# A change to a kernel

A Trainium2 kernel in raw Bass for eight cores. Each change is traced through the code before it is run; then its result is given, and at the end why.

## The inputs

From the reference program:

~~~python
kernel_name = 'mk_seq_postln_d1_jaxref_r8_28b925'
_drawn_inputs = setup_inputs
def setup_inputs(seed: int=0):
    np.random.seed(seed)
    _w = jnp.asarray
    def _L0_attn_setup():
        import math
        import jax, jax.numpy as jnp
        import numpy as np
        B, T, C, H = (8, 128, 128, 16)
        HD = C // H
        key = jax.random.key(seed)
        ks = jax.random.split(key, 7)
        return {'x': jax.random.normal(ks[0], (B, T, C), dtype=jnp.float32), 'Wattn': jax.random.normal(ks[1], (C, 3 * C), dtype=jnp.float32) * 0.02, 'battn': jax.random.normal(ks[2], (3 * C,), dtype=jnp.float32) * 0.02, 'Wproj': jax.random.normal(ks[3], (C, C), dtype=jnp.float32) * 0.02, 'bproj': jax.random.normal(ks[4], (C,), dtype=jnp.float32) * 0.02, 'embk': jax.random.normal(ks[5], (T, HD), dtype=jnp.float32) * 0.02, 'embv': jax.random.normal(ks[6], (T, HD), dtype=jnp.float32) * 0.02}
    _L0_attn_in = _L0_attn_setup()
    def _L0_ffn_setup():
        import jax, jax.numpy as jnp
        import numpy as np
        B, S, H, I, E_ROUTED, TOP_K = (8, 256, 128, 256, 8, 2)
        def _expert(x, Wg, Wu, Wd):
            return jax.nn.silu(x @ Wg.T) * (x @ Wu.T) @ Wd.T
        key = jax.random.key(seed)
        ks = jax.random.split(key, 9)
        s = 0.02
        return {'x': jax.random.normal(ks[0], (B, S, H), dtype=jnp.float32), 'Wg_s': jax.random.normal(ks[1], (I, H), dtype=jnp.float32) * s, 'Wu_s': jax.random.normal(ks[2], (I, H), dtype=jnp.float32) * s, 'Wd_s': jax.random.normal(ks[3], (H, I), dtype=jnp.float32) * s, 'Wg': jax.random.normal(ks[4], (E_ROUTED, I, H), dtype=jnp.float32) * s, 'Wu': jax.random.normal(ks[5], (E_ROUTED, I, H), dtype=jnp.float32) * s, 'Wd': jax.random.normal(ks[6], (E_ROUTED, H, I), dtype=jnp.float32) * s, 'Wr': jax.random.normal(ks[7], (E_ROUTED, H), dtype=jnp.float32) * s, 'rb': jnp.zeros((E_ROUTED,), dtype=jnp.float32)}
    _L0_ffn_in = _L0_ffn_setup()
    _d = {'L0_attn_x': _L0_attn_in['x'], 'L0_attn_Wattn': _L0_attn_in['Wattn'], 'L0_attn_battn': _L0_attn_in['battn'], 'L0_attn_Wproj': _L0_attn_in['Wproj'], 'L0_attn_bproj': _L0_attn_in['bproj'], 'L0_attn_embk': _L0_attn_in['embk'], 'L0_attn_embv': _L0_attn_in['embv'], 'L0_ffn_Wg_s': _L0_ffn_in['Wg_s'], 'L0_ffn_Wu_s': _L0_ffn_in['Wu_s'], 'L0_ffn_Wd_s': _L0_ffn_in['Wd_s'], 'L0_ffn_Wg': _L0_ffn_in['Wg'], 'L0_ffn_Wu': _L0_ffn_in['Wu'], 'L0_ffn_Wd': _L0_ffn_in['Wd'], 'L0_ffn_Wr': _L0_ffn_in['Wr'], 'L0_ffn_rb': _L0_ffn_in['rb']}
    _x0 = _d['L0_attn_x']
    _d['L0_attn_x'] = jax.random.normal(jax.random.fold_in(jax.random.key(seed), 1), (16, 256, 128), dtype=_x0.dtype)
    del _x0
    return _d
def setup_inputs(seed=0):
    import zlib
    import numpy as np
    out = dict(_drawn_inputs(seed))
    spreads = {'L0_ffn_rb': (0.0, 0.8)}
    factors = {'L0_attn_Wattn': 7.242,
     'L0_attn_battn': 8.0,
     'L0_attn_Wproj': 6.179,
     'L0_attn_bproj': 2.747,
     'L0_attn_embk': 8.0,
     'L0_attn_embv': 8.0,
     'L0_ffn_Wg_s': 6.703,
     'L0_ffn_Wu_s': 6.509,
     'L0_ffn_Wd_s': 6.449,
     'L0_ffn_Wg': 8.0,
     'L0_ffn_Wu': 8.0,
     'L0_ffn_Wd': 8.0,
     'L0_ffn_Wr': 8.0}
    for name, (base, spread) in spreads.items():
        noise = np.random.default_rng([zlib.crc32(name.encode()), seed]).standard_normal(out[name].shape)
        drawn = base * np.exp(spread * noise) if base else spread * noise
        out[name] = jnp.asarray(drawn.astype(out[name].dtype))
    for name, factor in factors.items():
        out[name] = (out[name] * factor).astype(out[name].dtype)
    return out
~~~

## The kernel

This version passes the check below. Parts that the changes do not touch are left out, as marked.

~~~python
from contextlib import ExitStack
import concourse.bass as bass
from concourse import mybir
ALU = mybir.AluOpType
ACT = mybir.ActivationFunctionType
AX = mybir.AxisListType
F32 = mybir.dt.float32
F16 = mybir.dt.float16
BF16 = mybir.dt.bfloat16
I32 = mybir.dt.int32
CORES = 8
P = 128
# ... lines 13 to 28 left out
def layer_norm_step(nc, dve, chain, base, src, src_ready, w, step):
    if step > 1:
        dve.wait_ge(chain, base + w.before(step))
# ... lines 32 to 39 left out
    elif step == 2:
        nc.vector.tensor_scalar(w.half, w.mean_var[:, :, 1], EPS, 0.5, ALU.add, ALU.mult).then_inc(chain, 1)
    elif step == 3:
        nc.vector.tensor_scalar(w.root.bitcast(I32), w.half.bitcast(I32), -0.5, w.ROOT_BITS, ALU.mult,
                                ALU.add).then_inc(chain, 1)
    elif step == 4:
        nc.vector.tensor_tensor(w.prod, w.half, w.root, ALU.mult).then_inc(chain, 1)
    elif step == 5:
        nc.vector.tensor_tensor(w.square, w.prod, w.root, ALU.mult).then_inc(chain, 1)
    elif step == 6:
        nc.vector.scalar_tensor_tensor(out=w.square, in0=w.square, scalar=-5.0 / 3.0, in1=w.square, op0=ALU.add,
                                       op1=ALU.mult).then_inc(chain, 1)
    elif step == 7:
        for to in (w.root, w.prod):
            nc.vector.scalar_tensor_tensor(out=to, in0=w.square, scalar=1.25, in1=to, op0=ALU.add,
                                           op1=ALU.mult).then_inc(chain, 1)
    elif step == 8:
        nc.vector.tensor_tensor(w.square, w.prod, w.root, ALU.mult).then_inc(chain, 1)
        nc.vector.tensor_scalar(w.half, w.root, -1.5 ** 3, None, ALU.mult).then_inc(chain, 1)
    elif step == 9:
        nc.vector.scalar_tensor_tensor(out=w.root, in0=w.square, scalar=-2.0 / 3.0, in1=w.half, op0=ALU.add,
                                       op1=ALU.mult).then_inc(chain, 1)
def layer_norm_apply(nc, dve, root_ready, value, dst, src, w, done):
    dve.wait_ge(root_ready, value)
    for i in range(w.rows):
        nc.vector.tensor_scalar(dst[:, i, :], src[:, i, :], w.mean_var[:, i, 0:1], w.root[:, i:i + 1], ALU.subtract,
                                ALU.mult).then_inc(done, 1)
def attention_and_experts(nc, x, first, Wkv, xT1, bv, Wp, bp, ekrows, evrows, Wup, Wdn, WrT, rb,
                          ident_in, masks_in, quad_mask_in, seld_in, causal_in, tri_in, out):
    B, T, C = x.shape
    D = C // H
    REL = T - P
    G = T // 8
    PAIRS = G // 2
    SCALE = 1.0 / float(D) ** 0.5
    QUADS = H // 4
    E1, I = Wup.shape[2], Wup.shape[3]
    E = E1 - 1
    TILES = B * T // P
    CH = T // P
# ... lines 80 to 86 stand in the diff
    assert B == 2 and C == P and T == 2 * P and D == 8 and I == 2 * P
    ctx = ExitStack()
    with ctx:
        def sem(name):
            return ctx.enter_context(nc.semaphore(name))
        def sb(name, shape, dt):
            return ctx.enter_context(nc.sbuf_tensor(name, shape, dt))
        xTh = sb("xTh", [P, TILES * P], F16)
        xTl = sb("xTl", [P, TILES * P], F16)
# ... lines 96 to 99 left out
        wrh = sb("wrh", [P, E], F16)
        wrl = sb("wrl", [P, E], F16)
        rb_bc = sb("rb_bc", [P, E], F32)
        tri = sb("tri", [P, E, E], F32)
# ... lines 104 to 106 left out
        sums = [sb(f"sums{n}", [P, G], F32) for n in range(B)]
        sums_turned = [sb(f"sums_turned{n}", [G, P], F32) for n in range(B)]
# ... lines 109 to 111 left out
        ln = [LayerNorm(sb, f"ln{n}", CH) for n in range(B)]
        ln2 = [LayerNorm(sb, f"ln2_{c}", CH) for c in range(B)]
# ... lines 114 to 120 stand in the diff
        rank = sb("rank", [P, CH, E], F32)
        weight = [sb(f"weight{c}", [P, CH, E1], F32) for c in range(B)]
        w32 = sb("w32", [P, 2, E1 * I], F32)
        wr32 = sb("wr32", [P, E], F32)
        first_in = sb("first_in", [P, T + C + 2], F32)
        wkv = sb("wkv", [P, 2 * C], F32)
        wq, wk, wv = first_in[:, T:T + C], wkv[:, 0:C], wkv[:, C:2 * C]
        bqk_col = first_in[:, T + C:T + C + 2]
        bks_col = sb("bks_col", [P, 1], F32)
        bv_bc = sb("bv_bc", [P, C], F32)
        bp_bc = sb("bp_bc", [P, C], F32)
        masks = sb("masks", [P, 2, P], F16)
        quad_mask = sb("quad_mask", [P, 32], F16)
        seld = sb("seld", [P, 8 * D], F16)
        causal_sel = sb("causal_sel", [P, P + 32], BF16)
# ... lines 136 to 142 stand in the diff
        xTb = [first_in[:, 0:T], sb("xTb1", [P, T], F32)]
        xb = [sb(f"xb{m}", [P, 2, C], F32) for m in range(B)]
        qs = [sb(f"qs{m}", [P, 2, T], F16) for m in range(B)]
        qbd = sb("qbd", [P, 2, G, P], F16)
        quads = sb("quads", [P, QUADS * (G * 32 + 2 * T)], F16)
        q_quad = quads[:, 0:QUADS * G * 32].rearrange("p (q g c) -> p q g c", q=QUADS, g=G)
        q_spread, k_spread = (quads[:, at:at + QUADS * T].rearrange("p (q t) -> p q t", q=QUADS)
# ... lines 150 to 157 stand in the diff
        WB = [P * (g // (G // 2) + 1) for g in range(G)]
        PB = [sum(WB[:g]) for g in range(G)]
        prob = sb("prob", [P, sum(WB)], F32)
        pt0 = sb("pt0", [P, G * P], F32)
        pt1 = sb("pt1", [P, G * P // 2], F32)
        z1 = sb("z1", [P, H // 4, T], F32)
        z2 = sb("z2", [P, H, 4, 16], F32)
        S = [ctx.enter_context(nc.psum_tensor(f"S{i}", [P, 512], F32)) for i in range(4)]
        TB = [ctx.enter_context(nc.psum_tensor(f"TB{i}", [P, 512], F32)) for i in range(3)]
        XB = ctx.enter_context(nc.psum_tensor("XB", [P, 512], F32))
        by_unit = qbd[:, :, :, :].rearrange("p a g c -> p (a g c)").bitcast(F32)
        acc = [by_unit[:, TOK * c:TOK * (c + 1)].rearrange("p (i c) -> p i c", i=CH) for c in range(0, 2)]
        res = [by_unit[:, TOK * c:TOK * (c + 1)].rearrange("p (i c) -> p i c", i=CH) for c in range(2, 4)]
        sg = [by_unit[:, TOK * i:TOK * (i + 1)] for i in range(4, 4 + HELD)]
        hid = [by_unit[:, TOK * i:TOK * (i + 1)] for i in range(4 + HELD, 4 + 2 * HELD)]
        hidh, hidl = ([quads[:, TOK * i:TOK * (i + 1)] for i in range(at, at + KEPT)] for at in (0, KEPT))
# ... lines 174 to 192 left out
        wkv_in = sem("wkv_in")
        bv_in = sem("bv_in")
        bp_in = sem("bp_in")
        masks_ready = sem("masks_ready")
# ... lines 197 to 200 left out
        ek_in = sem("ek_in")
# ... lines 202 to 207 left out
        warm_ready = sem("warm_ready")
        prob_zeroed = sem("prob_zeroed")
# ... lines 210 to 215 stand in the diff
        q_ready = sem("q_ready")
        k_ready = sem("k_ready")
# ... lines 218 to 232 stand in the diff
        q_spread_in = sem("q_spread_in")
        k_spread_in = sem("k_spread_in")
# ... lines 235 to 238 left out
        q2_done = sem("q2_done")
# ... lines 240 to 257 left out
        x1_done = sem("x1_done")
# ... lines 259 to 268 left out
        gate_done = sem("gate_done")
        rank_chain = sem("rank_chain")
# ... lines 271 to 279 left out
        eps_ready = sem("eps_ready")
# ... lines 281 to 285 left out
        ORDER = [15, 14, 13, 12, 11, 10, 1, 0, 9, 8, 3, 2, 7, 6, 5, 4]
# ... lines 287 to 289 left out
        GROUPS = [(28, 1), (28, 0), (24, 1), (24, 0), (20, 1), (20, 0), (0, 0), (16, 1), (16, 0), (4, 0), (12, 0),
# ... lines 291 to 294 left out
        BY_DVE = [[2, 4, 7, 9], [1, 3, 4, 5, 7, 9, 10]]
        BY_ACT = [[i for i in range(NG) if i not in by_dve] for by_dve in BY_DVE]
# ... lines 297 to 299 left out
        GP = G // 4
        PIECES = [3, 2, 0, 1]
        PIECE_AT = [0, 4, 6, 12]
# ... lines 303 to 308 left out
        def y_ready_wait(eng, n, i):
            eng.wait_ge(y_ready, n * len(Y_ORDER) + Y_ORDER.index(i) + 1)
        def y_out_wait(eng, n, i):
            if i in Y_ACT:
                eng.wait_ge(y_out_a, n * len(Y_ACT) + Y_ACT.index(i) + 1)
            else:
                eng.wait_ge(y_out_v, n * len(Y_DVE) + Y_DVE.index(i) + 1)
        def group_out_wait(eng, n, g):
            done, by = (tr_out_a, BY_ACT) if g in BY_ACT[n] else (tr_out_v, BY_DVE)
            eng.wait_ge(done, sum(map(len, by[:n])) + count(g, by[n]))
# ... lines 319 to 323 left out
        def by_head(part, g0, groups):
            return (qbd[:, part, g0:g0 + groups, :].rearrange("p g (h t) -> p g h t", h=H),
                    qs[0][:, part, 8 * g0:8 * (g0 + groups)].rearrange("p (g t) -> p g t", t=8).unsqueeze(2)
                    .broadcast_to([P, groups, H, 8]),
                    masks[:, 0, :].rearrange("p (h t) -> p h t", h=H).unsqueeze(1).broadcast_to([P, groups, H, 8]))
# ... lines 329 to 338 left out
        def _(sp):
            def spill_q(m):
                sp.wait_ge(qlo_done, m + 1)
                for a in range(2):
                    sp.dma_start(qd[m][a].rearrange("d h t -> h d t"),
                                 qs[m][:, a, 0:qd[m].shape[3]]).then_inc(q_spill[m], 16)
            def spread_q(m):
                sp.wait_ge(q_spill[m], 32)
                src = qd[m].rearrange("a d h t -> (a d) (h t)")
                sp.dma_start(q2rep[m][:, :, :].rearrange("p h t -> p (h t)"),
                             src.unsqueeze(1).broadcast_to([2 * D, 8, src.shape[1]])).then_inc(q2rep_in[m], 16)
# ... lines 350 to 368 left out
            def spread_rden(n):
                sp.wait_ge(rden_spill[n], 16)
                sp.dma_start(rden[n][:, :], rdend[n].unsqueeze(0).broadcast_to([D, H, T])).then_inc(y1_back[n], 16)
            def spill_y2(n):
                y_out_wait(sp, n, 2)
                y_out_wait(sp, n, 3)
                for quad in range(4):
                    at = slice(32 * quad, 32 * quad + 32)
                    sp.dma_start(y2d[n][quad, 0:32 * Z2_ROW].rearrange("(p f) -> p f", p=32),
                                 z2[at, :, :, :].rearrange("p h w j -> p (h w j)")).then_inc(y2_spill[n][quad // 2], 16)
# ... lines 379 to 381 left out
                    sp.dma_start(yT2[n][:, P * half:P * half + P].rearrange("p (w j) -> p w j", j=16),
                                 own_windows(n, half)).then_inc(y2_back[n], 16)
# ... lines 384 to 392 stand in the diff
            sp.dma_start(bv_bc[:, :], bv.partition_broadcast(P)).then_inc(bv_in, 16)
            sp.dma_start(ident[:, :], ident_in).then_inc(ident_ready, 16)
# ... lines 395 to 397 left out
            spill_quads(0, (qlo_done, 2), qs[1], q_quad_spill)
            spill_q(1)
            spill_quads(1, (klo_done, 2), ks[1], k_quad_spill)
# ... lines 401 to 424 left out
            for c in range(B):
                sp.wait_ge(fin_done, (c + 1) * CH)
                sp.dma_start(o[:, c * CH:c * CH + CH, :], res[c][:, :, :]).then_inc(stored, 16)
            sp.wait_ge(stored, 16 * B)
        @block.gpsimd
        def _(pool):
            for base, width in ((0, P), (PB[G // 2], 2 * P)):
                by_group = prob[:, base:base + G // 2 * width].rearrange("p (g w) -> p g w", w=width)
# ... lines 433 to 448 stand in the diff
                                        bp_bc[:, :].unsqueeze(1).broadcast_to([P, 2, C]), ALU.add).then_inc(xpb_done, 1)
            def low_half(i, hi, lo):
                pool.wait_ge(w32_in, 16 * (i + 1))
                nc.gpsimd.tensor_tensor(lo, w32[:, i % 2, :], hi, ALU.subtract).then_inc(w_lo_done, 1)
            def load_weights(i, src):
# ... lines 454 to 471 stand in the diff
                    pool.dma_start(wuph[:, w, :, :].rearrange("p e i -> p (e i)"),
# ... lines 473 to 477 left out
            pool.wait_ge(ev_in, 16)
# ... lines 479 to 484 stand in the diff
            pool.wait_ge(router_in, 3 * 16)
# ... lines 486 to 488 left out
            nc.gpsimd.tensor_tensor(wrl[:, :], wr32[:, :], wrh[:, :], ALU.subtract).then_inc(wr_done, 1)
# ... lines 490 to 493 left out
            pool.dma_start(wdnh[:, :, :, :].rearrange("p e a c -> p (e a c)"),
# ... lines 495 to 500 stand in the diff
                pool.wait_ge(hi_done, n + 1)
                nc.gpsimd.tensor_tensor(hidl[n % KEPT][:, :], hid[n % HELD][:, :], hidh[n % KEPT][:, :],
                                        ALU.subtract).then_inc(lo_done, 1)
# ... lines 504 to 506 left out
        def _(pe):
# ... lines 508 to 510 left out
            def project_q(m, bank_):
# ... lines 512 to 518 stand in the diff
                    last = nc.tensor.matmul(bank_[:, C * i:C * i + C], xTb[m][:, P * i:P * i + P], wv, start=True,
                                            stop=True)
                last.then_inc(v_ready, 1)
# ... lines 522 to 544 stand in the diff
            def by_token_wait(n, o):
                if n == 0 and o in (0, 2, 4, 8):
                    pe.wait_ge(sel_done, (0, 2, 4, 8).index(o) + 1)
                if o in PIECE_AT:
                    i = PIECE_AT.index(o)
                    if n or i >= 2:
                        pe.wait_ge(q2_done, 2 + i + 1 if n else i - 1)
            def scores(n, o):
# ... lines 553 to 556 left out
                elif n and o < 2:
                    pe.wait_ge(exp_done, n * PAIRS - 1 + o)
                elif n:
# ... lines 560 to 564 left out
                if n == 0:
# ... lines 566 to 570 left out
                    if o == 0:
                        pe.wait_ge(klo_done, n + 1)
# ... lines 573 to 575 left out
                else:
                    for a in range(2):
                        for quad in range(QUADS):
                            at = slice(32 * quad, 32 * quad + 32)
# ... lines 580 to 597 left out
            def turn(n, i):
                g0, blk = GROUPS[i]
                done = 1 + max(ORDER.index(g0 // 2), ORDER.index(g0 // 2 + 1))
                pe.wait_ge(exp_done, n * PAIRS + done)
# ... lines 602 to 607 left out
                for j in range(4):
                    at = PB[g0 + j] + P * blk
# ... lines 610 to 628 left out
            def relative(n, i, blk):
# ... lines 630 to 635 left out
                for jj in range(8):
                    j = 8 * (i - 2) + jj
                    for half in range(blk, 2):
                        for u in range(2):
                            w = slice(4 * u, 4 * u + 4)
                            at = 64 * half + 32 * u
# ... lines 642 to 648 left out
            def turn_sums(n):
                pe.wait_ge(rden_done, n + 1)
                nc.tensor.transpose(TB[2][0:G, 0:P], sums[n][:, :], ident[:, :]).then_inc(sums_ready, 1)
# ... lines 652 to 663 left out
            def turn_rows(n):
                pe.wait_ge(x1_done, 2 * n + 2)
# ... lines 666 to 668 left out
            def router(c):
                pe.wait_ge(xl_done, c + 1)
                pe.wait_ge(wr_done, 2)
                for t in range(c * CH, c * CH + CH):
                    o = LG[:, E * t:E * t + E]
                    xh, xl = xTh[:, P * t:P * t + P], xTl[:, P * t:P * t + P]
                    nc.tensor.matmul(o, xh, wrh[:, :], start=(t == c * CH), stop=False, skip_group_check=True)
# ... lines 676 to 680 left out
            project_q(0, XB[:, 0:T])
            project_k(0, S[3][:, 0:T])
            project_v(0, S[2])
            keep_warm(6)
            pe.wait_ge(seld_ready, 16)
            select(0)
            pe.wait_ge(qlo_done, 1)
# ... lines 688 to 694 stand in the diff
                if o == 2:
                    select(2)
# ... lines 697 to 757 left out
            def down(n):
# ... lines 759 to 761 left out
                elif n >= 2:
                    pe.wait_ge(acc_done, (n - 1 if n < B * E1 - 1 else n - 3) * CH)
# ... lines 764 to 780 left out
            for c in range(B):
                for e in range(E1):
# ... lines 783 to 789 left out
                    if c == 0 and e == PROJECT_AT:
                        project_out(1)
                    if c == 0 and e == TURN_AT:
# ... lines 793 to 796 left out
        def _(act):
            def bias_q(m):
                act.wait_ge(q_ready, m + 1)
# ... lines 800 to 813 stand in the diff
                if n and o in (0, 12):
                    act.wait_ge(tr_ready, n * NG - (2 if o == 0 else 0))
                W2 = 16 * (j + 1)
                for a in range(2):
                    g = 2 * j + a
                    last = nc.scalar.activation(prob[:, PB[g]:PB[g] + W2], bank(o, n)[:, 256 * a:256 * a + W2],
                                                ACT.Exp, bias=nmax[:, g:g + 1], accum_out=sums[n][:, g:g + 1])
                last.then_inc(exp_done, 1)
            def turned(n, i):
                g0, blk = GROUPS[i]
                act.wait_ge(tr_ready, n * NG + i + 1)
                dst = pt1[:, P * (g0 - G // 2):P * (g0 - G // 2) + 512] if blk else pt0[:, P * g0:P * g0 + 512]
# ... lines 826 to 840 left out
            def take_sums(n):
                act.wait_ge(sums_ready, n + 1)
                nc.scalar.activation(sums_turned[n][:, :], TB[2][0:G, 0:P], ACT.Copy).then_inc(sums_out, 1)
            def rows_hi(n):
                act.wait_ge(xturn_ready, n + 1)
# ... lines 846 to 853 stand in the diff
            bias_q(0)
            act.wait_ge(bks_ready, 1)
            bias_k(0, S[3][:, 0:T])
            bias_q(1)
            bias_k(1, XB[:, T:2 * T])
            act.wait_ge(prob_zeroed, 4)
            for n in range(B):
# ... lines 861 to 866 left out
                    if SLOT[n][i] is None:
                        turned(n, i)
# ... lines 869 to 874 stand in the diff
                    rows_hi(0)
                take_y(n, 2)
            def silu(n):
# ... lines 878 to 880 left out
                nc.scalar.activation(sg[n % HELD][:, :], GU[n % HELD][:, 0:TOK], ACT.Silu).then_inc(silu_done, 1)
# ... lines 882 to 886 left out
            for c in range(B):
                for n in range(c * UNITS, (c + 1) * UNITS):
                    silu(n)
                    if n == 2 * TURN_AT:
# ... lines 891 to 896 left out
            act.wait_ge(eps_ready, 1)
            nc.scalar.activation(root_warm[:, :], eps_col[:, :], ACT.Sqrt)
            act.wait_ge(ln2_chain, ln2[0].count() + ln2[1].before(2))
# ... lines 900 to 917 stand in the diff
                for quad in range(first_quad, first_quad + 2):
                    nc.vector.tensor_tensor(*by_quad_head(quad), ALU.mult).then_inc(quad_v, 1)
            def q_by_token(m, p):
                dve.wait_ge(q2rep_in[m], 16)
                nc.vector.tensor_tensor(*by_token(m, p), ALU.mult).then_inc(q2_done, 1)
            def take_selected(s):
                g = G - 4 * (s + 1)
                dve.wait_ge(sel_ready, s + 1)
                nc.vector.tensor_tensor(q2[0][:, g:g + 4, :], SEL[s][:, :].rearrange("p (g c) -> p g c", g=4),
                                        masks[:, 1, :].unsqueeze(1).broadcast_to([P, 4, P]), ALU.mult).then_inc(sel_done, 1)
            def maxima(n, o):
# ... lines 929 to 931 left out
                nc.vector.tensor_reduce(nmax[:, 2 * j:2 * j + 2],
                                        bank(o, n)[:, :].rearrange("p (a w) -> p a w", a=2)[:, :, 0:W2],
                                        AX.X, ALU.max, negate=True).then_inc(max_done, 1)
            def turned(n, i):
                g0, blk = GROUPS[i]
# ... lines 937 to 955 left out
            def normalise(n):
                dve.wait_ge(y1_back[n], 32)
                dve.wait_ge(y2_back[n], 32)
                nc.vector.tensor_tensor(yT2[n][:, :], yT1[n][:, :], yT2[n][:, :], ALU.add).then_inc(ysum_done, 1)
                dve.wait_ge(ysum_done, n + 1)
                nc.vector.tensor_tensor(yT1[n][:, :], yT2[n][:, :], rden[n][:, :], ALU.mult).then_inc(yT_done, 1)
            def first_norm_step(n, step):
                if step == 0:
                    dve.wait_ge(proj_ready, n + 1)
                    dve.wait_ge(xpb_done, n + 1)
                    nc.vector.tensor_tensor(xpb[n][:, :, :], rows, xpb[n][:, :, :], ALU.add).then_inc(residual_done, 1)
# ... lines 967 to 971 left out
            def rows_lo(n):
                dve.wait_ge(xh_done, n + 1)
                nc.vector.tensor_tensor(xTl[:, n * T:n * T + T], XB[:, 0:T], xTh[:, n * T:n * T + T],
                                        ALU.subtract).then_inc(xl_done, 1)
            def add_bias(c):
                dve.wait_ge(logit_ready, c + 1)
                nc.vector.tensor_tensor(logit[:, c * CH:c * CH + CH, :],
                                        LG[:, E * CH * c:E * CH * (c + 1)].rearrange("p (t e) -> p t e", e=E),
                                        rb_bc[:, :].unsqueeze(1).broadcast_to([P, CH, E]), ALU.add).then_inc(logit_done, 1)
# ... lines 981 to 983 left out
            nc.vector.memset(eps_col[:, :], EPS).then_inc(eps_ready, 1)
            nc.vector.memset(nmax[:, :], 0.0).then_inc(nmax_ready, 1)
            for m in range(B):
                nc.vector.memset(v1[m][:, :, :, D:32], 0.0).then_inc(v_rest_ready, 1)
# ... lines 988 to 1001 stand in the diff
            take_v(0, S[2])
# ... lines 1003 to 1014 stand in the diff
                if o == 15:
                    q_by_token(1, PIECES[0])
# ... lines 1017 to 1019 left out
            invert(0)
            maxima(1, 0)
# ... lines 1022 to 1034 stand in the diff
            for i in BY_DVE[1]:
                if SLOT[1][i] is None:
# ... lines 1037 to 1039 left out
            for step in range(LayerNorm.STEPS + 2):
                first_norm_step(0, step)
# ... lines 1042 to 1044 left out
            def hidden(n):
# ... lines 1046 to 1048 left out
                nc.vector.tensor_tensor(hid[n % HELD][:, :], sg[n % HELD][:, :], GU[n % HELD][:, TOK:2 * TOK],
                                        ALU.mult).then_inc(hid_done, 1)
            def add(n):
                c, e = n // E1, n % E1
                dve.wait_ge(down_ready, n + 1)
                if e == 0:
                    dve.wait_ge(rank_chain, (c + 1) * RANK)
                    dve.wait_ge(ones_done, 2)
                    dve.wait_ge(x1_done, 2 * c + 2)
                for i in range(CH):
                    if e:
                        dve.wait_ge(acc_done, (n - 1) * CH + i + 1)
                    nc.vector.scalar_tensor_tensor(out=acc[c][:, i, :], in0=down_bank(n)[:, P * i:P * i + P],
                                                   scalar=weight[c][:, i, e:e + 1], in1=acc[c][:, i, :],
                                                   op0=ALU.mult, op1=ALU.add).then_inc(acc_done, 1)
            def rank_step(c, step):
                mine = gate[:, c * CH:c * CH + CH, :].unsqueeze(3).broadcast_to([P, CH, E, E])
# ... lines 1066 to 1090 stand in the diff
                if step < LayerNorm.STEPS:
                    layer_norm_step(nc, dve, ln2_chain, c * ln2[0].count(), acc[c],
                                    lambda i: (acc_done, (c + 1) * SUMS - CH + i + 1), ln2[c], step)
                else:
                    layer_norm_apply(nc, dve, ln2_chain, (c + 1) * ln2[0].count(), res[c], acc[c], ln2[c], fin_done)
            def between(n, slot):
                c, e = n // E1, n % E1
                at = 3 * e + slot
                if at == 1:
                    add_bias(c)
# ... lines 1101 to 1107 stand in the diff
                        for step in range(2 * first, min(2 * first + 2, LayerNorm.STEPS + 2)):
                            first_norm_step(1, step)
                    if at == 3 * TURN_AT:
                        rows_lo(1)
                if c == 1:
                    first = at - (3 * (LAG - 1) + 1)
                    if 0 <= first <= LayerNorm.STEPS:
                        finish_step(0, first)
            for c in range(B):
                for e in range(E1):
# ... lines 1118 to 1120 left out
                    if n >= LAG and not c * E1 <= n < c * (E1 + FLUSH):
                        add(n - LAG)
# ... lines 1123 to 1125 left out
                for n in range((c + 1) * E1 - LAG, (c + 1) * E1 - LAG + (FLUSH, LAG)[c]):
                    add(n)
            for step in range(2):
                finish_step(1, step)
# ... lines 1130 to 1136 stand in the diff
            for name, (shape, dtype) in inputs.items()}
    out = nc.dram_tensor("out_0", inputs["x"][0], F32, kind="ExternalOutput").ap()
    attention_and_experts(nc, *args.values(), out)
    return nc
def kernel(L0_attn_x, L0_attn_Wattn, L0_attn_battn, L0_attn_Wproj, L0_attn_bproj, L0_attn_embk,
# ... lines 1142 to 1148 left out
    B, T, C = x.shape
    mine = B // CORES
    E = L0_ffn_Wr.shape[0]
# ... lines 1152 to 1164 left out
    by_head = (p[None, :] // 8 == p[:, None] // 8)
    by_token = (p[None, :] % 8 == p[:, None] % 8)
    masks = np.concatenate([by_head, by_token], 1).astype(np.float16)
# ... lines 1168 to 1184 left out
    for core in range(CORES):
# ... lines 1186 to 1192 left out
~~~

## The check

Each version is built for the chip and then run in the instruction-level simulator with its race detector on. The run must end, and the outputs must be finite and agree with the reference within bounds. A version can fail by a data race, a semaphore race, a deadlock, NaN or inf, wrong values, a read of memory that it has not written, or a refusal by the build. The simulator fills memory that was never written with NaN and refuses most reads of bytes that still belong to an earlier tile.

## Change 1, to the kernel above

~~~diff
--- before.py
+++ after.py
@@ -80,7 +80,7 @@
     TOK = T
     UNITS = 2 * E1
     SUMS = E1 * CH
-    RANK = 7
+    RANK = 8
     LAG, KEPT = 4, 10
     HELD = 5
     FLUSH = 1
@@ -114,7 +114,9 @@
         eps_col = sb("eps_col", [P, 1], F32)
         std = sb("std", [P, CH], F32)
         root_warm = sb("root_warm", [P, 1], F32)
+        silu_warm = sb("silu_warm", [P, 1], F32)
         logit = sb("logit", [P, TILES, E], F32)
+        half_turn = sb("half_turn", [P, TILES, E], F32)
         gate = sb("gate", [P, TILES, E], F32)
         gt = sb("gt", [P, CH, E, E], F32)
         eq = sb("eq", [P, CH, E, E], F32)
@@ -136,7 +138,6 @@
         warm = sb("warm", [P, P], BF16)
         ESW = T + 8
         ek32 = sb("ek32", [P, ESW], F32)
-        ekd = sb("ekd", [P, ESW], F32)
         ekh = sb("ekh", [P, ESW], F16)
         ekl = sb("ekl", [P, ESW], F16)
         evw = sb("evw", [P, 2, 16, 8, D], F32)
@@ -150,8 +151,6 @@
                               for at in (QUADS * G * 32, QUADS * (G * 32 + T)))
         q2rep = [sb("q2rep0", [P, H, T // 2], F16), sb("q2rep1", [P, H, T], F16)]
         q2 = [sb(f"q2_{m}", [P, G, P], F16) for m in range(B)]
-        qf = sb("qf", [P, T], F32)
-        kf = sb("kf", [P, T], F32)
         ks = [sb(f"ks{m}", [P, 2, T], F16) for m in range(B)]
         v1 = [sb(f"v1_{m}", [P, 2, H, 32], F32) for m in range(B)]
         nmax = sb("nmax", [P, G], F32)
@@ -210,6 +209,7 @@
         v_rest_ready = sem("v_rest_ready")
         nmax_ready = sem("nmax_ready")
         bks_ready = sem("bks_ready")
+        wk_scaled = sem("wk_scaled")
         ek_ready = sem("ek_ready")
         w_lo_done = sem("w_lo_done")
         wr_done = sem("wr_done")
@@ -218,15 +218,11 @@
         qhi_done = sem("qhi_done")
         qlo_done = sem("qlo_done")
         khi_done = sem("khi_done")
-        qf_done = sem("qf_done")
-        kf_done = sem("kf_done")
         klo_done = sem("klo_done")
         v_ready = sem("v_ready")
         v_done = sem("v_done")
         qbdh_v = sem("qbdh_by_vector")
         qbdl_v = sem("qbdl_by_vector")
-        qbdh_p = sem("qbdh_by_pool")
-        qbdl_p = sem("qbdl_by_pool")
         quad_v = sem("quads_by_vector")
         q_quad_spill = sem("q_quad_spill")
         k_quad_spill = sem("k_quad_spill")
@@ -384,9 +380,9 @@
             def load_xb(n):
                 sp.dma_start(xb[n][:, :, :], x[n].rearrange("(i p) c -> p i c", p=P)).then_inc(xb_in[n], 16)
             sp.dma_start(first_in[:, :], first).then_inc(xT_in[0], 16)
+            sp.dma_start(masks[:, :, :].rearrange("p a s -> p (a s)"), masks_in).then_inc(masks_ready, 16)
             sp.dma_start(wkv[:, :], Wkv).then_inc(wkv_in, 16)
             sp.dma_start(ek32[:, :], ekrows).then_inc(ek_in, 16)
-            sp.dma_start(masks[:, :, :].rearrange("p a s -> p (a s)"), masks_in).then_inc(masks_ready, 16)
             sp.dma_start(seld[:, :], seld_in).then_inc(seld_ready, 16)
             sp.dma_start(xTb[1][:, :], xT1).then_inc(xT_in[1], 16)
             sp.dma_start(causal_sel[:, :], causal_in).then_inc(causal_ready, 16)
@@ -433,16 +429,6 @@
                 for part in range(2):
                     g = part * G // 4
                     nc.gpsimd.memset(by_group[:, g:g + G // 4, width - P + 8 * g + 16:width], 0.0).then_inc(prob_zeroed, 1)
-            pool.wait_ge(ek_in, 16)
-            nc.gpsimd.tensor_tensor(ekd[:, :], ek32[:, :], ek32[:, 0:1].broadcast_to([P, ESW]), ALU.subtract).then_inc(ek_ready, 1)
-            pool.wait_ge(ek_ready, 2)
-            nc.gpsimd.tensor_copy(ekh[:, :], ekd[:, :]).then_inc(ek_ready, 1)
-            pool.wait_ge(ek_ready, 3)
-            nc.gpsimd.tensor_tensor(ekl[0:64, :], ekd[0:64, :], ekh[0:64, :], ALU.subtract).then_inc(ek_ready, 1)
-            def q_lo(p):
-                nc.gpsimd.tensor_tensor(*by_head(1, p * GP, GP), ALU.mult).then_inc(qbdl_p, 1)
-            def q_hi(p):
-                nc.gpsimd.tensor_tensor(*by_head(0, p * GP, GP), ALU.mult).then_inc(qbdh_p, 1)
             def residual(n):
                 pool.wait_ge(xb_in[n], 16)
                 nc.gpsimd.tensor_tensor(xpb[n][:, :, :], xb[n][:, :, :],
@@ -454,18 +440,6 @@
                 if i >= 2:
                     pool.wait_ge(w_lo_done, i - 1)
                 pool.dma_start(w32[:, i % 2, :], src).then_inc(w32_in, 16)
-            pool.wait_ge(kf_done, 1)
-            nc.gpsimd.tensor_tensor(ks[0][:, 1, :], kf[:, :], ks[0][:, 0, :], ALU.subtract).then_inc(klo_done, 1)
-            pool.wait_ge(masks_ready, 16)
-            pool.wait_ge(qlo_done, 1)
-            q_lo(PIECES[1])
-            pool.wait_ge(qf_done, 1)
-            nc.gpsimd.tensor_tensor(qs[1][:, 1, :], qf[:, :], qs[1][:, 0, :], ALU.subtract).then_inc(qlo_done, 1)
-            pool.wait_ge(kf_done, 2)
-            nc.gpsimd.tensor_tensor(ks[1][:, 1, :], kf[:, :], ks[1][:, 0, :], ALU.subtract).then_inc(klo_done, 1)
-            for p in PIECES[2:]:
-                q_lo(p)
-                q_hi(p)
             def load_up():
                 load_weights(0, Wup[:, 0, :, :].rearrange("p e i -> p (e i)"))
                 for w in range(2):
@@ -479,6 +453,7 @@
             load_up()
             pool.wait_ge(bp_in, 16)
             residual(0)
+            pool.wait_ge(q2_done, 2 + len(PIECES))
             pool.wait_ge(wup_hi_in[0], 16)
             low_half(0, wuph[:, 0, :, :].rearrange("p e i -> p (e i)"),
                      wupl[:, 0, :, :].rearrange("p e i -> p (e i)"))
@@ -495,6 +470,7 @@
                            Wdn.rearrange("p e a c -> p (e a c)")).then_inc(wdn_hi_in, 16)
             load_weights(2, Wdn.rearrange("p e a c -> p (e a c)"))
             pool.wait_ge(wdn_hi_in, 16)
+            pool.wait_ge(x1_done, 2)
             low_half(2, wdnh[:, :, :, :].rearrange("p e a c -> p (e a c)"),
                      wdnl[:, :, :, :].rearrange("p e a c -> p (e a c)"))
             def low(n):
@@ -512,7 +488,7 @@
                 pe.wait_ge(xT_in[m], 16)
                 nc.tensor.matmul(bank_, wq, xTb[m][:, :], start=True, stop=True).then_inc(q_ready, 1)
             def project_k(m, bank_):
-                pe.wait_ge(wkv_in, 16)
+                pe.wait_ge(wk_scaled, 1)
                 nc.tensor.matmul(bank_, wk, xTb[m][:, :], start=True, stop=True).then_inc(k_ready, 1)
             def project_v(m, bank_):
                 for i in range(2):
@@ -522,23 +498,18 @@
             def select(s):
                 g = G - 4 * (s + 1)
                 if s == 3:
-                    pe.wait_ge(qf_done, 1)
-                    pe.wait_ge(kf_done, 2)
+                    pe.wait_ge(qlo_done, 2)
+                    pe.wait_ge(klo_done, 2)
                 for a in range(2):
-                    if a == 0:
-                        pe.wait_ge(qbdh_v, min(s, 2) + 1)
-                    elif s < 2:
-                        pe.wait_ge(qbdl_v, s + 1)
-                    else:
-                        pe.wait_ge(qbdl_p, 1)
+                    pe.wait_ge((qbdh_v, qbdl_v)[a], min(s, 2) + 1)
                     last = nc.tensor.matmul(SEL[s][64 * a:64 * a + 64, :], seld[:, :],
                                             qbd[:, a, g:g + 4, :].rearrange("p g c -> p (g c)"),
                                             start=True, stop=True, tile_position=(0, 64 * a))
                 last.then_inc(sel_ready, 1)
             def by_head_wait(n, o):
                 if n == 0 and o in PIECE_AT[2:]:
-                    pe.wait_ge(qbdh_p, PIECE_AT.index(o) - 1)
-                    pe.wait_ge(qbdl_p, PIECE_AT.index(o))
+                    pe.wait_ge(qbdh_v, PIECE_AT.index(o) + 2)
+                    pe.wait_ge(qbdl_v, PIECE_AT.index(o) + 2)
                 elif n and o == 0:
                     pe.wait_ge(quad_v, QUADS)
                     pe.wait_ge(k_spread_in, 4 * 16)
@@ -688,7 +659,7 @@
             project_q(1, XB[:, 0:T])
             project_k(1, XB[:, T:2 * T])
             pe.wait_ge(khi_done, 1)
-            pe.wait_ge(ek_ready, 4)
+            pe.wait_ge(ek_ready, 3)
             pe.wait_ge(causal_ready, 16)
             for o in range(PAIRS):
                 scores(0, o)
@@ -800,14 +771,9 @@
                 if m:
                     act.wait_ge(k_ready, m + 1)
                 nc.scalar.activation(qs[m][:, 0, :], XB[:, 0:T], ACT.Identity, bias=bqk_col[:, 0:1]).then_inc(qhi_done, 1)
-                if m:
-                    nc.scalar.activation(qf[:, :], XB[:, 0:T], ACT.Identity, bias=bqk_col[:, 0:1]).then_inc(qf_done, 1)
             def bias_k(m, kb):
                 act.wait_ge(k_ready, m + 1)
-                if m:
-                    act.wait_ge(klo_done, m)
-                for to, done in ((ks[m][:, 0, :], khi_done), (kf[:, :], kf_done)):
-                    nc.scalar.activation(to, kb, ACT.Identity, bias=bks_col[:, 0:1], scale=SCALE).then_inc(done, 1)
+                nc.scalar.activation(ks[m][:, 0, :], kb, ACT.Identity, bias=bks_col[:, 0:1]).then_inc(khi_done, 1)
             def exps(n, o):
                 j = ORDER[o]
                 act.wait_ge(max_done, n * PAIRS + o + 1)
@@ -846,8 +812,8 @@
                 nc.scalar.activation(xTh[:, n * T:n * T + T], XB[:, 0:T], ACT.Copy).then_inc(xh_done, 1)
             def gates(c):
                 act.wait_ge(logit_done, c + 1)
-                nc.scalar.activation(gate[:, c * CH:c * CH + CH, :], logit[:, c * CH:c * CH + CH, :],
-                                     ACT.Sigmoid).then_inc(gate_done, 1)
+                nc.scalar.activation(half_turn[:, c * CH:c * CH + CH, :], logit[:, c * CH:c * CH + CH, :], ACT.Tanh,
+                                     scale=0.5).then_inc(gate_done, 1)
             act.wait_ge(nmax_ready, 1)
             nc.scalar.activation(nmax[:, 0:1], nmax[:, 0:1], ACT.Exp)
             act.wait_ge(xT_in[0], 16)
@@ -869,6 +835,9 @@
                 if n == 0:
                     exps(1, 0)
                     exps(1, 1)
+                else:
+                    act.wait_ge(eps_ready, 1)
+                    nc.scalar.activation(silu_warm[:, :], eps_col[:, :], ACT.Silu)
                 take_y(n, 0)
                 take_sums(n)
                 if n:
@@ -900,18 +869,26 @@
             nc.scalar.activation(std[:, :], ln2[1].mean_var[:, :, 1], ACT.Sqrt, bias=eps_col[:, 0:1]).then_inc(std_done, 1)
         @block.vector
         def _(dve):
-            def split_q_lo():
-                dve.wait_ge(qhi_done, 1)
-                nc.vector.scalar_tensor_tensor(out=qs[0][:, 1, :], in0=XB[:, 0:T], scalar=bqk_col[:, 0:1],
-                                               in1=qs[0][:, 0, :], op0=ALU.add, op1=ALU.subtract).then_inc(qlo_done, 1)
+            def split_lo(to, hi, bank_, bias, done):
+                nc.vector.scalar_tensor_tensor(out=to, in0=bank_, scalar=bias, in1=hi, op0=ALU.add,
+                                               op1=ALU.subtract).then_inc(done, 1)
+            def split_q_lo(m):
+                dve.wait_ge(qhi_done, m + 1)
+                split_lo(qs[m][:, 1, :], qs[m][:, 0, :], XB[:, 0:T], bqk_col[:, 0:1], qlo_done)
+            def split_k_lo(m, kb):
+                dve.wait_ge(khi_done, m + 1)
+                split_lo(ks[m][:, 1, :], ks[m][:, 0, :], kb, bks_col[:, 0:1], klo_done)
             def take_v(m, vb):
                 dve.wait_ge(v_ready, m + 1)
                 nc.vector.tensor_tensor(v1[m][:, :, :, 0:D],
                                         vb[:, 0:2 * C].rearrange("p (b h d) -> p b h d", b=2, h=H),
                                         bv_bc[:, :].rearrange("p (h d) -> p h d", h=H).unsqueeze(1)
                                         .broadcast_to([P, 2, H, D]), ALU.add).then_inc(v_done, 1)
-            def q_hi(p):
-                nc.vector.tensor_tensor(*by_head(0, p * GP, GP), ALU.mult).then_inc(qbdh_v, 1)
+            def q_by_head(g0, groups):
+                nc.vector.tensor_tensor(*by_head(0, g0, groups), ALU.mult).then_inc(qbdh_v, 1)
+                if g0 == G - 4:
+                    dve.wait_ge(qlo_done, 1)
+                nc.vector.tensor_tensor(*by_head(1, g0, groups), ALU.mult).then_inc(qbdl_v, 1)
             def quads(first_quad):
                 dve.wait_ge(q_spread_in, 4 * 16)
                 dve.wait_ge(quad_mask_ready, 16)
@@ -988,14 +965,18 @@
             nc.vector.memset(ekl[64:P, :], 0.0).then_inc(ek_ready, 1)
             dve.wait_ge(xT_in[0], 16)
             nc.vector.tensor_scalar(bks_col[:, :], bqk_col[:, 1:2], SCALE, None, ALU.mult).then_inc(bks_ready, 1)
+            dve.wait_ge(wkv_in, 16)
+            nc.vector.tensor_scalar(wk, wk, SCALE, None, ALU.mult).then_inc(wk_scaled, 1)
+            dve.wait_ge(ek_in, 16)
+            nc.vector.tensor_scalar(ekh[:, :], ek32[:, :], ek32[:, 0:1], None, ALU.subtract).then_inc(ek_ready, 1)
+            split_q_lo(0)
             dve.wait_ge(masks_ready, 16)
-            dve.wait_ge(qhi_done, 1)
-            split_q_lo()
-            for s in range(2):
-                nc.vector.tensor_tensor(*by_head(0, G - 4 * (s + 1), 4), ALU.mult).then_inc(qbdh_v, 1)
-                if s == 0:
-                    dve.wait_ge(qlo_done, 1)
-                nc.vector.tensor_tensor(*by_head(1, G - 4 * (s + 1), 4), ALU.mult).then_inc(qbdl_v, 1)
+            q_by_head(G - 4, 4)
+            split_k_lo(0, S[3][:, 0:T])
+            q_by_head(G - 8, 4)
+            dve.wait_ge(ek_ready, 2)
+            nc.vector.scalar_tensor_tensor(out=ekl[0:64, :], in0=ek32[0:64, :], scalar=ek32[0:64, 0:1], in1=ekh[0:64, :],
+                                           op0=ALU.subtract, op1=ALU.subtract).then_inc(ek_ready, 1)
             take_selected(0)
             take_selected(1)
             dve.wait_ge(bv_in, 16)
@@ -1003,12 +984,15 @@
             for o in range(PAIRS):
                 maxima(0, o)
                 if o == 0:
-                    q_hi(PIECES[1])
+                    split_q_lo(1)
+                    split_k_lo(1, XB[:, T:2 * T])
+                if o in (0, 3, 8):
+                    q_by_head(GP * PIECES[1 + (0, 3, 8).index(o)], GP)
                 if o == 2:
                     take_selected(2)
                 if o == 5:
                     take_selected(3)
-                if o in (4, 8):
+                if o in (4, 9):
                     q_by_token(0, PIECES[2 if o == 4 else 3])
                 if o in (11, 13):
                     quads(0 if o == 11 else 2)
@@ -1022,13 +1006,13 @@
             q_by_token(1, PIECES[1])
             maxima(1, 1)
             take_v(1, XB)
+            q_by_token(1, PIECES[2])
+            q_by_token(1, PIECES[3])
             take_y(0, 1)
             for o in range(2, PAIRS):
                 maxima(1, o)
                 if o == 2:
                     take_y(0, 3)
-                if o in (3, 5):
-                    q_by_token(1, PIECES[o // 2 + 1])
                 for i in BY_DVE[1]:
                     if SLOT[1][i] == o:
                         turned(1, i)
@@ -1066,25 +1050,29 @@
                 other = gate[:, c * CH:c * CH + CH, :].unsqueeze(2).broadcast_to([P, CH, E, E])
                 if step == 0:
                     dve.wait_ge(gate_done, c + 1)
+                    nc.vector.tensor_scalar(gate[:, c * CH:c * CH + CH, :], half_turn[:, c * CH:c * CH + CH, :], 0.5, 0.5,
+                                            ALU.mult, ALU.add).then_inc(rank_chain, 1)
+                elif step == 1:
+                    dve.wait_ge(rank_chain, c * RANK + 1)
                     nc.vector.tensor_tensor(gt[:, :, :, :], other, mine, ALU.is_gt).then_inc(rank_chain, 1)
-                elif step == 1:
+                elif step == 2:
                     nc.vector.tensor_tensor(eq[:, :, :, :], other, mine, ALU.is_equal).then_inc(rank_chain, 1)
-                elif step == 2:
-                    dve.wait_ge(rank_chain, c * RANK + 2)
+                elif step == 3:
+                    dve.wait_ge(rank_chain, c * RANK + 3)
                     nc.vector.tensor_tensor(eq[:, :, :, :], eq[:, :, :, :],
                                             tri[:, :, :].unsqueeze(1).broadcast_to([P, CH, E, E]),
                                             ALU.mult).then_inc(rank_chain, 1)
-                elif step == 3:
-                    dve.wait_ge(rank_chain, c * RANK + 3)
-                    nc.vector.tensor_tensor(gt[:, :, :, :], gt[:, :, :, :], eq[:, :, :, :], ALU.add).then_inc(rank_chain, 1)
                 elif step == 4:
                     dve.wait_ge(rank_chain, c * RANK + 4)
-                    nc.vector.tensor_reduce(rank[:, :, :], gt[:, :, :, :], AX.X, ALU.add).then_inc(rank_chain, 1)
+                    nc.vector.tensor_tensor(gt[:, :, :, :], gt[:, :, :, :], eq[:, :, :, :], ALU.add).then_inc(rank_chain, 1)
                 elif step == 5:
                     dve.wait_ge(rank_chain, c * RANK + 5)
-                    nc.vector.tensor_scalar(rank[:, :, :], rank[:, :, :], 1.5, None, ALU.is_lt).then_inc(rank_chain, 1)
+                    nc.vector.tensor_reduce(rank[:, :, :], gt[:, :, :, :], AX.X, ALU.add).then_inc(rank_chain, 1)
                 elif step == 6:
                     dve.wait_ge(rank_chain, c * RANK + 6)
+                    nc.vector.tensor_scalar(rank[:, :, :], rank[:, :, :], 1.5, None, ALU.is_lt).then_inc(rank_chain, 1)
+                elif step == 7:
+                    dve.wait_ge(rank_chain, c * RANK + 7)
                     nc.vector.tensor_tensor(weight[c][:, :, 1:E1], rank[:, :, :], gate[:, c * CH:c * CH + CH, :],
                                             ALU.mult).then_inc(rank_chain, 1)
             def finish_step(c, step):
@@ -1101,7 +1089,7 @@
                 if 4 <= at < 4 + RANK:
                     rank_step(c, at - 4)
                 if c == 0:
-                    if at == 3 * PROJECT_AT - 2:
+                    if at == 3 * PROJECT_AT - 1:
                         normalise(1)
                     first = at - (3 * PROJECT_AT + 1)
                     if 0 <= first < 6:
@@ -1130,7 +1118,7 @@
             dve.wait_ge(std_done, 1)
             nc.vector.reciprocal(ln2[1].root, std[:, :]).then_inc(root_done, 1)
             layer_norm_apply(nc, dve, root_done, 1, res[1], acc[1], ln2[1], fin_done)
-PROJECT_AT, TURN_AT = 6, 8
+PROJECT_AT, TURN_AT = 4, 8
 def build_program(inputs):
     nc = bass.Bass("TRN2", target_bir_lowering=False)
     args = {name: nc.dram_tensor(f"in_{name}", shape, mybir.dt.from_np(dtype), kind="ExternalInput").ap()
~~~

### Trace

1. The diff in order.
- RANK becomes 8. `silu_warm` and `half_turn` are added. `ekd`, `qf`, `kf` and the semaphores `qf_done`, `kf_done`, `qbdh_p`, `qbdl_p` go. `wk_scaled` is added.
- SP: the `masks` load moves before `wkv`.
- Pool: the ek work, the low halves of q and k and the `qbd` pieces go. Waits on `q2_done` 6 and `x1_done` 2 come in.
- PE: `project_k` waits `wk_scaled`. `select`, `by_head_wait` and the `ek_ready` count change.
- ACT: the qf/kf copies go, `bias_k` drops its scale, `gates` writes `half_turn` with Tanh, and a Silu warm-up is added.
- DVE: it scales `wk`, makes `ekh`/`ekl`, splits q and k for both m, fills all of `qbd`, moves `q_by_token`, and gains a rank step.
- `normalise(1)` moves to `3*PROJECT_AT-1`, and PROJECT_AT becomes 4.

2. Space and names. Removed per partition are 264*4 + 2*256*4 = 3104 bytes. Added are 4 bytes and 4*8*4 = 128 bytes. The footprint shrinks.

3. `wk` scaled in place. DVE waits `wkv_in` 16, then writes `wkv[:, 0:C]` and raises `wk_scaled` to 1. PE waits for 1 before `project_k(0)`. Does `project_v`, which reads `wv`, lose its guard? Its wait sat in `project_k`, and `project_k(0)` precedes `project_v(0)` on PE. `wk_scaled` implies `wkv_in`, and the scaling does not touch the `wv` columns. The result is (SCALE*wk)x + SCALE*b, as before.

4. ek rows. `ek_ready` goes 1 (memset of `ekl[64:P]`), 2 (`ekh`), 3 (`ekl[0:64]`), all from DVE. The RAW on `ekh` has `dve.wait_ge(ek_ready, 2)`, and PE waits 3. `ek32` is behind `ek_in` 16. The value is (ek32 - s) - ekh, unchanged. The pointer scalar starts at the same partition as the inputs.

5. The m=0 split. `split_q_lo(0)` waits `qhi_done` 1 and reads XB. PE waits `qlo_done` 1 before `project_q(1)` overwrites XB. `split_k_lo(0)` waits `khi_done` 1 and reads S[3]. `bks_col` was written by DVE itself: ACT waited `bks_ready` 1 before raising `khi_done`, so the wait carries that order. Can PE overwrite S[3] too early? `scores(0,0)` has `pe.wait_ge(klo_done, n + 1)`, now raised by the very instruction that reads S[3]. In0 is the only PSUM input, and the fp16 output goes to SBUF, so the operands are legal.

6. The m=1 split. After `maxima(0,0)`, DVE waits `qhi_done` 2 and reads `XB[:, 0:T]`. ACT, after raising `qhi_done` to 2, runs `bias_k(1, XB[:, T:2*T])`, a read of the other half of the same bank. Does anything order the two reads? `split_q_lo(1)` waits only for `qhi_done`, and `maxima(0,0)` follows `scores(0,0)`, which needs no `khi_done` 2 in the printed lines. So the order is not enforced. The Trainium skill's PSUM page counts ScalarE read with VectorE read on one bank and quadrant as a collision when they occur together.
How close in time are they? From `k_ready` 2, ACT needs two 256-column activations, each about 280 + 213 ns with its pointer bias, roughly 0.9 µs together as they overlap a little. DVE must first await the whole of `scores(0,0)` and then run a PSUM reduction of up to 2*256 columns, about 0.65 µs. The score matmuls precede that reduction, so overlap looks improbable, though the number of matmuls stands in lines left out. No bytes are changed by either read. This stays as a residual risk.

7. Reuse of XB. PE's `select(3)` now waits `qlo_done` 2 and `klo_done` 2. These imply both DVE reads of XB, and `klo_done` 2 implies `khi_done` 2, hence ACT's reads. DVE raises them in iteration o=0, so PE is not stuck.

8. `qbd` pieces, G=32, GP=8. `q_by_head(28,4)` gives 1 and `(24,4)` gives 2. At o=0 groups 16..23 give 3, at o=3 groups 0..7 give 4, and at o=8 groups 8..15 give 5. `select(0)` waits 1, `select(1)` 2, and `select(2)` at group 20 waits 3. Scores at o=6 (pair 1) wait 2+2 = 4, and o=12 (pair 7) wait 5. o=4 (pair 11, groups 22, 23) is covered by `select(2)`, issued at o=2 on PE. `maxima(0,3)` needs no score after 3, and `maxima(0,8)` none after 8, so no cycle appears.

9. Tokens. `q2_done`: o=4 gives 1 and o=9 gives 2. Scores(0,6) wait 1 and scores(0,12) wait 2, with DVE at 9 needing only score 9. For m=1 four calls make 3..6, all before `take_y(0,1)`, and the PE waits 3 to 6 fit. `q2[1]` is its own buffer. `q2rep_in[1]` was already awaited by the first of these calls, so the later two add no dependence.

10. Pool waits. `q2_done` 6 equals 2 + len(PIECES), the full total. The calls need DMA by SP and no Pool work after that wait in the printed lines. `x1_done` 2 belongs to n=0's norm, which needs `xpb_done` 1. `residual(0)` is issued earlier. `load_weights(2)` needs only `w_lo_done` 1, raised before. No cycle is found. The place of `residual(1)` is left out.

11. Gates and rank. Sigmoid = 0.5*tanh(x/2) + 0.5. DVE waits `gate_done`, writes `gate`, and raises the chain to 8c+1. `gt` waits 8c+1, `eq` follows it, `eq*tri` waits 8c+3, the sum 8c+4, the reduction 8c+5, the comparison 8c+6 and the weight 8c+7. The last makes 8c+8, matching `(c + 1) * RANK` in `add`. Steps run at 4..11, the last being e=3 slot 2. The first add of c=0 comes at n=4, and that of c=1 at n=13 (e=4). Both come later in DVE order. `logit` and `half_turn` slices are distinct per c. Tanh's error near 1e-7 is far below the usual gaps between gates.

12. PROJECT_AT. `normalise(1)` runs at 11 (e=3), `project_out(1)` at e=4, and the norm steps at 13..18, still well before `rows_lo(1)` at 24. `normalise` waits on DMAs of y that were started by attention, so PE at e=4 gets `yT_done` 2. The relation of `first_norm_step(1, 0)` at e=4 slot 1 to the projection is as at 6.

13. Silu warm-up: `eps_ready` 1 is awaited and `eps_col` was set by memset. The output is never used.

14. Weighing. Counts, aliases and values close. The riskiest new access is the DVE read of XB for m=1 beside ACT's read of its other half. Nothing printed orders the two, but both only read, and `maxima(0,0)` delays DVE past ACT's short work. The overwrite of XB that would harm data is closed by `pe.wait_ge(klo_done, 2)`. The forecast is a pass, with a bank conflict as the main alternative.

Verdict before the run: it passes the check (chance of passing: 74 in 100).

### Result

The version failed with a data race.

~~~text
PsumBankConflict: PSUM bank conflict (core 0): DVE READ(XB) and the earlier Activation READ(XB) both use PSUM bank 7, partitions 0-31, and nothing orders them: the earlier instruction is Activation instruction #5 and engine DVE is only synchronized with Activation instructions through #4.
Prior Instruction I-1791 : ACT Activation out=[dt.float16@ks1_set:[[512, 128], [1, 256]]] in=[dt.float32@XB_set+256:[[512, 128], [1, 256]], dt.float32@bks_col_set:[[1, 128], [1, 1]], 1, 0] func=ActivationFunctionType.Identity  update:S[khi_done]++1
Current Instruction I-2185 : DVE TensorScalarPtr out=[dt.float16@qs1_set+256:[[512, 128], [1, 256]]] in=[dt.float32@XB_set:[[512, 128], [1, 256]], dt.float32@first_in_set+384:[[386, 128], [1, 1]], dt.float16@qs1_set:[[512, 128], [1, 256]]] op0=AluOpType.add reverse0=False op1=AluOpType.subtract reverse1=False apply_transpose=False is_tensor_scalar_addr=False is_scalar_tensor_tensor=True is_tensor_tensor_scan=False negate_second_output=False  update:S[qlo_done]++1
~~~

## Trying a fix

Step 6 found it. I-1791, which raises `khi_done` to 2, and I-2185, `split_q_lo(1)`, share bank 7 (`XB`); DVE knows Activation only through #4. A repair can make DVE wait for `khi_done` 2 before that read, not only before `split_k_lo(1)`. The m=0 reads are ordered.

~~~diff
--- before.py
+++ after.py
@@ -985,4 +985,5 @@
                 maxima(0, o)
                 if o == 0:
+                    dve.wait_ge(khi_done, 2)
                     split_q_lo(1)
                     split_k_lo(1, XB[:, T:2 * T])
~~~

Activation #5 raises `khi_done` to 2, so both DVE splits of `XB` now follow both Activation reads. `bias_k(1)` needs only `k_ready` 2, which PE raises before `scores(0,0)`, so the earlier wait closes no cycle. No count or space changes. What remains is a fault hidden behind this one, in the moved `normalise(1)`, the `PROJECT_AT` of 4 or the Pool waits, whose neighbours are partly left out. Chance of passing: 85 in 100.

The patched version passed the check.

The run confirms that waiting for `khi_done` 2 before `split_q_lo(1)` removes the reported conflict and that the check then passes, so it found none of the hidden faults that the try still feared; the patched version was not run on a chip. The wait cures the fault. It gives up the overlap of that DVE read with ACT's `bias_k(1, ...)` and undoes no line of the change. Calling `split_k_lo(1, XB[:, T:2 * T])` first would supply the same order.

## Why change 1 failed

The deciding rule is on the Trainium skill's PSUM page: two engines on the same bank and 32-partition quadrant at once collide, reads against reads included, even at disjoint columns. The check asks for an order between any such pair.

Before the change ACT itself produced `qf` and `kf`, and Pool subtracted from those SBUF copies, so DVE did not read XB for the m=1 split.

On a chip, an actual overlap would raise `PSUM_COLLISION` and mostly give wrong read data.

The trace in hindsight. Step 6 found the exact pair and wrote "So the order is not enforced", then let it go with "overlap looks improbable" and "No bytes are changed by either read". Neither ground clears the pair. The check asks for an ordering edge, and estimated durations supply none. The same skill page says that colliding reads mostly get wrong data, so unchanged bytes in the bank do not make the reads harmless.

Step 14 repeated the error: it called the pair the riskiest access and then closed a different one, PE's overwrite.

Step 5 treated m=0 correctly, though without naming why it differs: there q lies in XB and k in S[3], two banks, and ACT's next read of XB waits for `k_ready` 2, which PE raises after its wait for `qlo_done` 1.

To carry over. When a change makes a second engine read a PSUM bank directly, require that semaphores order that read against the other engine's accesses to the same bank and 32-partition quadrant, those before it and those after it, read or write, whichever columns they use. Once a pair is found unordered, a timing estimate does not close it.
